# A change to a kernel

A Trainium2 kernel in raw Bass for eight cores. Each change is traced through the code before it is run; then its result is given, and at the end why.

## The inputs

From the reference program:

~~~python
kernel_name = 'mk_macaron_d1_jaxref_2048_098491'
def setup_inputs(seed: int = 0):
    np.random.seed(seed)
    _w = jnp.asarray
    def _L0_attn_setup():
        import jax, jax.numpy as jnp
        import numpy as np
        EMBED_DIM = 2048
        NUM_HEADS = 32
        HEAD_DIM = EMBED_DIM // NUM_HEADS
        BATCH = 2
        SEQ_LEN = 2048
        key = jax.random.key(seed)
        ks = jax.random.split(key, 5)
        scale = 1.0 / np.sqrt(EMBED_DIM)
        x = jax.random.normal(ks[0], (BATCH, SEQ_LEN, EMBED_DIM), dtype=jnp.float32)
        Wq = jax.random.normal(ks[1], (EMBED_DIM, EMBED_DIM), dtype=jnp.float32) * scale
        Wk = jax.random.normal(ks[2], (EMBED_DIM, EMBED_DIM), dtype=jnp.float32) * scale
        Wv = jax.random.normal(ks[3], (EMBED_DIM, EMBED_DIM), dtype=jnp.float32) * scale
        Wo = jax.random.normal(ks[4], (EMBED_DIM, EMBED_DIM), dtype=jnp.float32) * scale
        return {'x': x, 'Wq': Wq, 'Wk': Wk, 'Wv': Wv, 'Wo': Wo}
    _L0_attn_in = _L0_attn_setup()
    def _L0_ffn_setup():
        import jax, jax.numpy as jnp
        import numpy as np
        EPS = 1e-05
        NUM_BITS = 8
        def _round_ste(x):
            return x + jax.lax.stop_gradient(jnp.round(x) - x)
        def _clamp_ste(x, lo=-1.0, hi=1.0):
            return x + jax.lax.stop_gradient(jnp.clip(x, lo, hi) - x)
        def ternary_quantize(w):
            scale = jnp.maximum(jnp.mean(jnp.abs(w)), EPS)
            q = _clamp_ste(_round_ste(w / scale))
            return scale * q
        def quantized_relu2(x, num_bits=NUM_BITS, eps=EPS):
            x = jnp.square(jax.nn.relu(x))
            xmax = jnp.maximum(jnp.max(x, axis=-1, keepdims=True), eps)
            num_steps = 2 ** num_bits - 1
            return _round_ste(x / xmax * num_steps) / num_steps * xmax
        key = jax.random.key(seed)
        k1, k2, k3 = jax.random.split(key, 3)
        B, S, D = (4, 2048, 2048)
        H = 4 * D
        std = 0.5 * D ** (-0.5)
        x = jax.random.normal(k1, (B, S, D), dtype=jnp.float32)
        c_fc = jax.random.normal(k2, (D, H), dtype=jnp.float32) * std
        c_proj = jax.random.normal(k3, (D, H), dtype=jnp.float32) * std
        return {'x': x, 'c_fc': c_fc, 'c_proj': c_proj}
    _L0_ffn_in = _L0_ffn_setup()
    _d = {
        "L0_attn_x": _L0_attn_in["x"],
        "L0_attn_Wq": _L0_attn_in["Wq"],
        "L0_attn_Wk": _L0_attn_in["Wk"],
        "L0_attn_Wv": _L0_attn_in["Wv"],
        "L0_attn_Wo": _L0_attn_in["Wo"],
        "L0_ffn_c_fc": _L0_ffn_in["c_fc"],
        "L0_ffn_c_proj": _L0_ffn_in["c_proj"],
    }
    _x0 = _d["L0_attn_x"]
    _d["L0_attn_x"] = jax.random.normal(jax.random.fold_in(jax.random.key(seed), 1), (8, 2048, 2048), dtype=_x0.dtype)
    del _x0
    return _d
~~~

## The kernel

This version passes the check below. Parts that the changes do not touch are left out, as marked.

~~~python
import numpy as np
import concourse.bass as bass
import concourse.mybir as mybir
from concourse.bass_utils import run_bass_kernel_spmd
from concourse.alu_op_type import AluOpType as OP
F32 = mybir.dt.float32
BF16 = mybir.dt.bfloat16
FP16 = mybir.dt.float16
FP8 = mybir.dt.float8e4
AF = mybir.ActivationFunctionType
AX = mybir.AxisListType
S = 2048
D = 2048
H = 8192
LN_EPS = 1e-5
T_EPS = 1e-5
NELEM_W = float(D * H)
MAGIC = 12582912.0
RND = 8388608.0
KB = 1024
NBANK = 6
TQ = 3
def piece_val(k):
    if k < 64:
        return 16 * (k // 4 + 1)
    if k < 68:
        return 16 * 16
    return 16 * (k // 4 - 1)
class Ffn:
    def __init__(self, nc, tag, before=None):
        self.tag = tag
        self.first = tag == "A"
        def sem(name):
            return nc.alloc_semaphore(f"{tag}_{name}")
        self.v0 = 0 if self.first else 128
        self.u0 = 0 if self.first else 16
        self.h0 = 0 if self.first else 2
        if self.first:
            self.yT = [sem(f"yT{i}") for i in range(4)]
            self.ul = [sem(f"ul{i}") for i in range(2)]
            self.w1ld = [sem(f"w1ld{i}") for i in range(3)]
            self.xm_t = sem("xm_t")
            self.xm_rq = sem("xm_rq")
            self.xm_sq = sem("xm_sq")
            self.xm_d = sem("xm_d")
            self.xm_b = sem("xm_b")
            self.xm_ev = sem("xm_ev")
            self.z1 = sem("z1")
            self.z2 = sem("z2")
            self.z3 = sem("z3")
# ... lines 51 to 57 stand in the diff
            self.mm2 = sem("mm2")
            self.ev2 = sem("ev2")
        else:
            self.yT, self.ul, self.w1ld = before.yT, before.ul, before.w1ld
            self.xm_t, self.xm_rq, self.xm_sq = before.xm_t, before.xm_rq, before.xm_sq
            self.xm_d, self.xm_b, self.xm_ev = before.xm_d, before.xm_b, before.xm_ev
            self.z1, self.z2, self.z3 = before.z1, before.z2, before.z3
        if self.first:
            self.wuld = [sem(f"wuld{i}") for i in range(6)]
            self.rx = [sem(f"rx{i}") for i in range(2)]
            self.vl = [sem(f"vl{i}") for i in range(3)]
        else:
            self.wuld, self.rx = before.wuld, before.rx
            self.vl = before.vl + [sem(f"vl{i}") for i in range(3, 7)]
        self.tT = sem("tT")
        self.wpe = sem("wpe")
        self.wsb = sem("wsb")
        self.wad = sem("wad")
        self.wrl = sem("wrl")
        self.wmx = sem("wmx")
        self.wust = [sem(f"wust{i}") for i in range(4)]
        self.sS = sem("sS")
        self.swd = sem("swd")
        self.swp = sem("swp")
        if not self.first:
            self.swst = [sem(f"swst{i}") for i in range(3)]
        self.vpe = sem("vpe")
        self.vsb = sem("vsb")
        self.vev = sem("vev")
        self.rst = [sem(f"rst{i}") for i in range(2)]
    def pairs1(self):
        return 16 if self.first else 32
    def blocks(self):
        return (2, 3) if self.first else (0, 1, 2, 3)
    def item0(self):
        return 64 if self.first else 0
    def bank1(self, role, n, xy):
        return 2 * ((role + (3 if self.first else 0) - n) % 4) + xy
    def bank2(self, role, m, xy):
        return 2 * ((role - m) % 4) + xy
    def w1slot(self, i):
        return (1, 0, 2)[i % 3] if self.first else i % 3
# ... lines 100 to 102 left out
        before = 0 if self.first else (160, 192, 160)[self.w1slot(i)]
        return before + sum(32 if self.w1raw(k) else 16
                            for k in range(i + 1) if self.w1slot(k) == self.w1slot(i))
    def wulot(self, wi):
        return wi if wi < 2 else 2 + (wi - 2) % 4
    def wucount(self, wi):
        before = 0 if self.first else (16, 16, 224, 224, 208, 208)[self.wulot(wi)]
        return before + (16 if wi < 2 else 16 * ((wi - 2) // 4 + 1))
    def vlcount(self, w):
        k = len(self.vl)
        before = 0 if self.first or w % k > 2 else (608, 592, 592)[w % k]
        return before + 16 * (w // k + 1)
RA, RB, RC, RD = 0, 1, 2, 3
# ... lines 116 to 146 left out
def build_program():
    nc = bass.Bass("TRN2", target_bir_lowering=False)
    x_h = nc.dram_tensor("x", [S, D], F32, kind="ExternalInput").ap()
    cfc_h = nc.dram_tensor("cfc", [16, 128, 8192], F32, kind="ExternalInput").ap()
    cpj_h = nc.dram_tensor("cpj", [16, 128, 8192], F32, kind="ExternalInput").ap()
# ... lines 152 to 155 left out
    w2d = nc.dram_tensor("w2d", [28, 128, 8192], FP8).ap()
    u_d = nc.dram_tensor("u_d", [64, 128, 1024], FP16).ap()
    uw_d = nc.dram_tensor("uw_d", [4, 32, 128, 1024], FP16).ap()
    x1d = nc.dram_tensor("x1d", [S, D], F32).ap()
# ... lines 160 to 174 left out
    O_ACC = 76 * KB
    O_W = 140 * KB
# ... lines 177 to 190 left out
    acc = at("acc", [128, 8 * 2048], F32, O_ACC)
# ... lines 192 to 208 left out
    tq = [at(f"tq{i}", [128, 4096], FP8, O_W + (20 + 4 * i) * KB) for i in range(TQ)]
# ... lines 210 to 243 left out
    A = Ffn(nc, "A")
    Cc = Ffn(nc, "C", A)
    sem = nc.alloc_semaphore
# ... lines 247 to 254 left out
    s_tq = sem("tq")
    s_t3 = sem("t3")
    s_q2st = [sem(f"q2st{i}") for i in range(3)]
    s_tst = [sem(f"tst{i}") for i in range(TQ)]
# ... lines 259 to 409 left out
    def pe_mm2_slab(te, kp, dp):
        i2 = kp * 4 + dp
        te.wait_ge(s_sign2, 8 * (i2 + 1))
        for tc in range(8):
# ... lines 414 to 420 left out
            else:
                te.wait_ge(A.ev2, n2 - NBANK + 1)
            for jl in range(16):
                if dp == 0 and tc == 0:
# ... lines 425 to 430 left out
    def pe_w2_pair(te, F, m, mid):
# ... lines 432 to 444 left out
        for k, (op, role, fresh) in enumerate(SLOTS):
            wi = m * 7 + k
            for xy in range(2):
                if xy == 0:
                    te.wait_ge(F.wuld[F.wulot(wi)], F.wucount(wi))
                if k == 0 and xy == 0:
# ... lines 451 to 456 left out
                    elif m == 1:
                        te.wait_ge(A.ev2, 128)
                if k == 1:
# ... lines 460 to 463 left out
                    else:
                        te.wait_ge(A.ev2, 126)
# ... lines 466 to 471 left out
                if k == 3:
# ... lines 473 to 476 left out
                    else:
                        te.wait_ge(A.ev2, 126)
# ... lines 479 to 489 left out
                for c in range(16):
                    ins = te.matmul(bank(b), held(op, c, xy),
                                    wu[F.wulot(wi)][:, c * 512:(c + 1) * 512],
# ... lines 493 to 497 left out
    def pe_mean(te, wi, b):
        te.wait_ge(s_part, wi + 1)
        te.matmul(ps[:, b * 512:b * 512 + 1], onesf[:], col(V_PART + wi),
                  start=True, stop=True).then_inc(s_tot, 1)
    def pe_ffn(te, F):
        first = F.first
# ... lines 504 to 540 left out
        if first:
            for kp in range(4):
                for dp in range(4):
                    pe_mm2_slab(te, kp, dp)
                    if kp == 0 and dp == 0:
                        pe_xmax_transpose(te, F, 1, 0)
                    if kp == 0 and dp == 2:
# ... lines 548 to 666 left out
    def act_mean(se, k, wi, p):
        se.wait_ge(s_wld[k % 4], piece_val(k))
        if wi == 1 and p == 0:
# ... lines 670 to 675 left out
        se.activation(out=out[:], in_=piece(k)[:], func=AF.Abs, bias=0.0, scale=1.0,
                      accum_out=pmat[:, p:p + 1]).then_inc(s_wfree, 1)
# ... lines 678 to 693 left out
        se.activation(out=wp2[k % 3][:], in_=wp2[k % 3][:], func=AF.Identity,
                      bias=col(V_PMAGIC), scale=col(V_INV + 1)).then_inc(s_r, 1)
    def act_sign2(se, k):
        i2 = k // 8
        se.wait_ge(s_r, 64 + k + 1)
        if k % 8 == 0:
# ... lines 700 to 703 left out
            if i2 >= 3:
                se.wait_ge(A.mm2, 8 * (i2 - 2))
                se.wait_ge(s_tq, 3 * ((i2 - 3) // 2 + 1))
# ... lines 707 to 710 left out
        se.activation(out=qs2[i2 % 3][:, (k % 8) * 1024:(k % 8 + 1) * 1024], in_=wp2[k % 3][:],
                      func=AF.Sign, bias=col(V_NMAGIC), scale=1.0,
                      saturate=False).then_inc(s_sign2, 1)
# ... lines 714 to 720 left out
        se.activation(out=us[w % 3][:, (n % 2) * 512:(n % 2 + 1) * 512], in_=bank(n % NBANK),
                      func=AF.Relu, bias=0.0, scale=1.0).then_inc(A.relu, 1)
# ... lines 723 to 732 left out
        se.activation(out=sb1[q][:], in_=bank(F.bank1(role, n, xy)), func=AF.Copy, bias=0.0,
                      scale=1.0).then_inc(F.wsb, 1)
    def act_w1_relu(se, F, n, q):
# ... lines 736 to 745 left out
        if k < 3:
            se.wait_ge(F.wad, 6 * n + q + 1)
            src = sb1[(0, 1, 2, 3, 4, 5)[q]][:]
        else:
            se.wait_ge(F.wpe, 14 * n + 13 + xy)
            src = bank(F.bank1(RA, n, xy))
        se.activation(out=us[jl][:, half * 512:(half + 1) * 512], in_=src, func=AF.Relu,
                      bias=0.0, scale=1.0).then_inc(F.wrl, 1)
    def act_w2_copy(se, F, m, q):
# ... lines 755 to 757 left out
        if m >= 1:
            se.wait_ge(F.vev, 14 * (m - 1) + q + 1)
        elif q == 0:
            if F.first:
                se.wait_ge(s_q2st[1], q2count(13))
                se.wait_ge(s_tq, 21)
                se.wait_ge(s_t3, 7)
                for i in (0, 1, 3):
                    se.wait_ge(F.wust[i], 16 * 16)
            else:
                for i in range(4):
                    se.wait_ge(F.wust[i], 16 * 32)
        role = (RA, RC, RA)[k]
        se.activation(out=sb2[q][:], in_=bank(F.bank2(role, m, xy)), func=AF.Copy, bias=0.0,
                      scale=1.0).then_inc(F.vsb, 1)
    def act_square(se, F, v):
        se.wait_ge(F.z1, F.v0 + v + 1)
        se.activation(out=zz[v % 2][:], in_=zz[v % 2][:], func=AF.Square, bias=0.0,
                      scale=1.0).then_inc(F.z2, 1)
    def act_xmax_sqrt(se, F, h):
        se.wait_ge(F.xm_rq, F.h0 + h + 1)
        se.activation(out=col(V_SQ + h * 8, 8), in_=col(V_RQ + h * 8, 8), func=AF.Sqrt,
                      bias=0.0, scale=1.0).then_inc(F.xm_sq, 1)
    def act_xmax_spread(se, F, h):
        se.wait_ge(F.xm_b, F.h0 + h + 1)
        lo = spread_bank(F, h)
        se.activation(out=mb[h][:], in_=ps[:, lo * 512:lo * 512 + 1024], func=AF.Copy, bias=0.0,
                      scale=1.0).then_inc(F.xm_ev, 1)
    def act_ln1(se, h, half):
        j = h * 2 + half
        se.wait_ge(s_lv, 8 + j + 1)
        se.activation(out=col(V_STD + half * 4, 4), in_=col(V_VAR + half * 4, 4), func=AF.Sqrt,
                      bias=0.0, scale=1.0).then_inc(s_ls, 1)
    def act_norm1(se, half):
        se.wait_ge(s_lc, half + 3)
        se.wait_ge(A.vpe, 4 if half == 0 else 14 * 7 + 10)
        for q in range(2):
            t = 8 + half * 4 + q
            se.activation(out=ynat(t), in_=acw[:, q * 2048:(q + 1) * 2048], func=AF.Identity,
                          bias=col(V_NB + LATE + half * 4 + q),
                          scale=col(V_RS + LATE + half * 4 + q)).then_inc(s_yn, 1)
    def act_xr(se, t):
# ... lines 800 to 807 stand in the diff
    def act_norm1_early(se, t):
        if t == 0:
            se.wait_ge(s_lc, 2)
            se.wait_ge(A.vpe, 14 * 6)
        se.wait_ge(s_xr[t % 2], 16 * (t // 2 + 1))
        se.activation(out=ynat(t), in_=xr[t % 2][:], func=AF.Identity, bias=col(V_NB + t),
                      scale=col(V_RS + t)).then_inc(s_yn, 1)
    def act_w1_pair(se, F, n, fill):
        for q in range(6):
            act_w1_copy(se, F, n, q)
            if q % 2:
                fill(q // 2)
        for q in range(8):
            act_w1_relu(se, F, n, q)
            if q % 2:
                fill(3 + q // 2)
    def act_w2_pair(se, F, m, squares):
        for q in range(6):
            act_w2_copy(se, F, m, q)
            if q % 2:
                squares(q // 2)
        for q in range(3, 7):
            squares(q)
    def act_ffn(se, F):
        first = F.first
        if first:
            for t in range(64):
                act_mean(se, t, 0, t)
                if t in (11, 21, 31, 41):
                    j = (t - 11) // 10
                    se.wait_ge(s_lv, j + 1)
                    se.activation(out=col(V_STD, 2), in_=col(V_VAR, 2), func=AF.Sqrt,
                                  bias=0.0, scale=1.0).then_inc(s_ls, 1)
            for u in ORD:
                act_sign(se, 64 + u, u)
            for s in range(16):
                for t in range(8):
                    if t % 2 == 0 and s < 15:
                        u = (s + 1) * 4 + ORD[t // 2]
                        act_sign(se, 64 + u, u)
                    if s in LN_SLABS and t == 7:
                        j = 4 + LN_SLABS.index(s)
                        se.wait_ge(s_lv, j + 1)
                        se.activation(out=col(V_STD, 2), in_=col(V_VAR, 2), func=AF.Sqrt,
                                      bias=0.0, scale=1.0).then_inc(s_ls, 1)
                    act_relu(se, s * 8 + t)
        else:
            for n in range(16):
                act_w1_pair(se, F, n, lambda p: None)
        v = 0
        p = 0
        k2 = 0
        for s in range(16):
            n = s if first else 16 + s
            if s == 2:
                act_xmax_sqrt(se, F, 0)
            def fill(q, s=s):
                nonlocal v, p, k2
                if s == 4 and q == 4:
                    act_xmax_spread(se, F, 0)
                if 6 <= s < 14 and q == 2:
                    act_square(se, F, v)
                    act_square(se, F, v + 1)
                    v += 2
                if first and q in (0, 3, 4, 5, 6) and p < 64:
                    act_mean(se, 128 + p, 1, p)
                    p += 1
                if first and s >= 14 and q in (0, 3, 4, 5, 6):
                    act_round2(se, k2)
                    act_sign2(se, k2)
                    k2 += 1
            act_w1_pair(se, F, n, fill)
        if first:
            steps = z_steps()
            for i2 in range(16):
                if i2 == 1:
                    act_xmax_sqrt(se, F, 1)
                if i2 == 3:
                    act_xmax_spread(se, F, 1)
                for t in range(8):
# ... lines 888 to 893 stand in the diff
                        k2 += 1
                    if i2 == 15 and t == 6:
                        act_ln1(se, 0, 0)
            act_ln1(se, 0, 1)
        pairs = 4 * len(F.blocks())
        late = 0
        early = 0
        for m in range(pairs):
            if not first and m == 2:
                act_xmax_sqrt(se, F, 1)
            todo = w2_items(len(F.blocks()), m)
            def squares(q):
                nonlocal v, late, early
                for _ in range(late):
                    act_square(se, F, v)
                    v += 1
# ... lines 910 to 915 stand in the diff
                if first and m >= 6 and q >= 3:
                    act_norm1_early(se, early)
                    if early < 6:
                        act_xr(se, early + 2)
                    early += 1
            act_w2_pair(se, F, m, squares)
            if first and m % 4 == 3:
                act_ln1(se, 1, m // 4)
                act_norm1(se, m // 4)
            if first and m == 3:
# ... lines 926 to 932 stand in the diff
            r = n * 4 + p
            se.wait_ge(s_wst[r % 2], 16 * (r // 2 + 1))
            se.activation(out=wb[n % 2][:, p * 2048:(p + 1) * 2048], in_=wst[r % 2][:],
                          func=AF.Copy, bias=0.0, scale=1.0).then_inc(s_cva, 1)
    def act_gram(se):
        for q in range(2):
            se.wait_ge(A.rst[q], 128)
        for n, (kind, cg, i, c0, w, eng) in enumerate(GT):
            if kind == "main" and i == 0 and cg in (1, 2):
                act_conv(se, cg - 1, (A.vpe, 14 * 8))
            if eng == "A":
                se.wait_ge(g_pe, n + 1)
                se.activation(out=G16[:, i * 2048 + c0:i * 2048 + c0 + w], in_=bank(n % 8, w),
                              func=AF.Copy, bias=0.0,
                              scale=(1.0 / 128 if kind == "main" else 1.0)).then_inc(g_evA, 1)
    def act_attn(se):
        act_gram(se)
        act_conv(se, 2, (p_ev, 16))
        act_conv(se, 3, (p_ev, 32))
        act_conv(se, 4, (p_ev, 48))
        act_conv(se, 5, (p_ev, 64))
        for ec in range(16):
            se.wait_ge(sc_mx, ec + 1)
            se.activation(out=wsm[:, ec * 2048:(ec + 1) * 2048],
                          in_=ps[:, (ec % 2) * 2048:(ec % 2 + 1) * 2048], func=AF.Exp,
                          bias=col(V_NM + ec), scale=16.0,
                          accum_out=col(V_SUM + ec)).then_inc(sc_exp, 1)
            if ec == 4:
                act_conv(se, 6, (sc_pe, 4))
            if ec == 8:
                act_conv(se, 7, (sc_pe, 8))
        for n in range(64):
            se.wait_ge(m_pe, n + 1)
            fc = n % 16
            se.activation(out=Mm[fc // 8][:, (fc % 8) * 2048 + (n // 16) * 512:
                                          (fc % 8) * 2048 + (n // 16 + 1) * 512],
                          in_=bank(n % 8), func=AF.Copy, bias=0.0, scale=1.0).then_inc(m_ev, 1)
        for n in range(64):
            se.wait_ge(n_pe, n + 1)
            se.activation(out=Nm[:, n * 512:(n + 1) * 512], in_=bank(n % 8), func=AF.Copy,
                          bias=0.0, scale=1.0).then_inc(n_ev, 1)
# ... lines 974 to 990 left out
        ve.reciprocal(out=rs, in_=std)
        ve.drain()
        ve.tensor_mul(out=tt, in0=rs, in1=rs)
        ve.drain()
        ve.tensor_mul(out=tt, in0=tt, in1=var)
        ve.drain()
        ve.tensor_scalar(out=tt, in0=tt, scalar1=-0.5, scalar2=1.5, op0=OP.mult, op1=OP.add)
        ve.drain()
        ve.tensor_mul(out=rs, in0=rs, in1=tt)
        ve.drain()
        mean = vec[:, V_MV + 2 * c:V_MV + 2 * (c + n)].rearrange("p (n k) -> p n k", k=2)[:, :, 0]
        return ve.scalar_tensor_tensor(out=col(V_NB + o, n), in0=mean, scalar=-1.0, in1=rs,
                                       op0=OP.mult, op1=OP.mult)
    def dve_aggr(ve, c, b):
        ve.bn_aggr(out=vec[:, V_MV + 2 * c:V_MV + 2 * c + 2], in_=bst[:, b * 24:(b + 1) * 24])
    def dve_var(ve, c, n):
        var = vec[:, V_MV + 2 * c:V_MV + 2 * (c + n)].rearrange("p (n k) -> p n k", k=2)[:, :, 1]
        return ve.tensor_scalar(out=col(V_VAR + c, n), in0=var, scalar1=LN_EPS, scalar2=None,
                                op0=OP.add)
# ... lines 1010 to 1030 left out
    def dve_mean(ve, wi):
        ve.wait_ge(s_wfree, 64 if wi == 0 else 192)
        ve.tensor_reduce(out=col(V_PART + wi), in_=pmat[:], axis=AX.X, op=OP.add).then_inc(s_part, 1)
    def dve_scale(ve, wi):
        ve.wait_ge(s_tot, wi + 1)
        sb = col(V_SB + wi)
        ve.tensor_scalar(out=sb, in0=mean_at(wi), scalar1=1.0 / NELEM_W,
                         scalar2=T_EPS, op0=OP.mult, op1=OP.max)
        ve.drain()
        ve.reciprocal(out=col(V_INV + wi), in_=sb)
        ve.drain()
        if wi == 0:
# ... lines 1043 to 1060 left out
        ve.tensor_scalar(out=piece(k)[:], in0=piece(k)[:], scalar1=col(V_INV + u // 64),
                         scalar2=MAGIC, op0=OP.mult, op1=OP.add).then_inc(s_r, 1)
# ... lines 1063 to 1071 left out
    def mean_at(wi):
        b = 6 if wi == 0 else A.bank1(RD, 13, 0)
# ... lines 1074 to 1089 left out
        ve.tensor_tensor(out=sb1[own][:], in0=bank(F.bank1(role, n, xy)), in1=sb1[own][:],
                         op=OP.add).then_inc(F.wad, 1)
    def dve_w1_max(ve, F, n, q):
# ... lines 1093 to 1096 left out
        if k < 3:
            ve.wait_ge(F.wad, 6 * n + q + 1)
            src = sb1[q][:]
        else:
            ve.wait_ge(F.wrl, 8 * n + q + 1)
            src = bank(F.bank1(RA, n, xy))
        if n % 16 == 0 and q in (0, 2):
            i = ve.tensor_scalar(out=m, in0=src, scalar1=0.0, scalar2=None, op0=OP.max)
        else:
            ve.wait_ge(F.wmx, 8 * n + q)
            i = ve.tensor_tensor(out=m, in0=src, in1=m, op=OP.max)
# ... lines 1108 to 1126 left out
        ve.tensor_tensor(out=out, in0=x, in1=y, op=OP.subtract).then_inc(F.tT, 1)
# ... lines 1128 to 1141 left out
        ve.tensor_tensor(out=s1, in0=a21, in1=a22, op=OP.add, saturate=False).then_inc(F.swd, 1)
        ve.wait_ge(F.swd, 2 * i + 1)
        ve.tensor_tensor(out=s2, in0=s1, in1=a11, op=OP.subtract,
                         saturate=False).then_inc(F.swd, 1)
        ve.tensor_tensor(out=s3, in0=a11, in1=a21, op=OP.subtract,
                         saturate=False).then_inc(F.swp, 1)
        ve.wait_ge(F.swd, 2 * i + 2)
        ve.wait_ge(F.swp, 2 * i + 1)
        ve.tensor_tensor(out=a21, in0=a12, in1=s2, op=OP.subtract,
                         saturate=False).then_inc(F.swp, 1)
    def dve_tq(ve, pr, q):
        s0, s1 = qs2[(2 * pr) % 3], qs2[(2 * pr + 1) % 3]
        b11, b21 = s0[:, 0:4096], s0[:, 4096:8192]
        b12, b22 = s1[:, 0:4096], s1[:, 4096:8192]
        if q == 0:
            ve.wait_ge(s_sign2, 8 * (2 * pr + 1) + 4)
            x, y = b12, b11
            if pr:
                ve.wait_ge(s_tst[0], 32 * pr)
        if q == 1:
            ve.wait_ge(s_sign2, 8 * (2 * pr + 2))
            ve.wait_ge(s_tq, 3 * pr + 1)
            x, y = b22, tq[0][:]
        if q == 2:
            ve.wait_ge(s_tq, 3 * pr + 2)
            x, y = b21, tq[1][:]
        if pr == 0:
            ve.wait_ge(s_wfree, 192)
        elif q:
            ve.wait_ge(s_tst[q], 16 * pr)
        ve.tensor_tensor(out=tq[q][:], in0=x, in1=y, op=OP.subtract, saturate=False).then_inc(s_tq, 1)
# ... lines 1173 to 1176 left out
        ve.tensor_reduce(out=mx, in_=ps[:, lo * 512:lo * 512 + 1024].rearrange("p (t k) -> p t k", k=128),
                         axis=AX.X, op=OP.max)
        ve.drain()
        ve.tensor_mul(out=m2, in0=mx, in1=mx)
        ve.drain()
        ve.tensor_scalar(out=m2, in0=m2, scalar1=col(V_EPSQ), scalar2=None, op0=OP.max)
        ve.drain()
        ve.reciprocal(out=rq, in_=m2)
        ve.drain()
        ve.tensor_scalar(out=rq, in0=rq, scalar1=255.0, scalar2=None,
                         op0=OP.mult).then_inc(F.xm_rq, 1)
# ... lines 1188 to 1190 left out
        ve.reciprocal(out=tt, in_=sq)
        ve.drain()
        ve.tensor_mul(out=tt, in0=tt, in1=rq)
        ve.drain()
        ve.tensor_add(out=tt, in0=tt, in1=sq)
        ve.drain()
        ve.tensor_scalar(out=tt, in0=tt, scalar1=0.5, scalar2=None, op0=OP.mult)
# ... lines 1198 to 1203 left out
        ve.tensor_scalar(out=col(V_SC + h * 8, 8), in0=col(V_M2 + h * 8, 8), scalar1=col(V_C),
                         scalar2=None, op0=OP.mult)
# ... lines 1206 to 1224 left out
        ve.tensor_tensor(out=zz[v % 2][:].rearrange("p (k c) -> p k c", c=512),
                         in0=ld[:].rearrange("p (k c) -> p k c", c=512), in1=m,
                         op=OP.mult).then_inc(F.z1, 1)
# ... lines 1228 to 1245 left out
        ve.tensor_scalar(out=aP[g % 2][:, jl * 1024:(jl + 1) * 1024], in0=zz[v % 2][:],
                         scalar1=RND, scalar2=RND, op0=OP.add,
                         op1=OP.subtract).then_inc(F.z3, 1)
    def dve_s(ve, F, rr, q):
# ... lines 1250 to 1255 left out
        if q == 0:
            ve.wait_ge(F.z3, F.v0 + F.item0() + 16 * (rr + 1))
            if rr == 0 and F.first:
                ve.wait_ge(A.mm2, 120)
                ve.wait_ge(s_tq, 24)
# ... lines 1261 to 1271 left out
        if q == 2:
            if rr == 0 and F.first:
                ve.wait_ge(s_sign2, 128)
                ve.wait_ge(s_tst[0], 256)
# ... lines 1276 to 1279 left out
        ve.tensor_tensor(out=out, in0=x, in1=y, op=op).then_inc(F.sS, 1)
    def dve_ev2(ve, kp, dp, tc):
        n2 = (kp * 4 + dp) * 8 + tc
        ve.wait_ge(A.mm2, n2 + 1)
        a = acc[:, tc * 2048 + dp * 512:tc * 2048 + (dp + 1) * 512]
        if n2 == 0:
            ve.wait_ge(A.wrl, 8 * 16)
        if kp == 0:
            ve.tensor_scalar(out=a, in0=bank(PLAIN2[n2 % NBANK]), scalar1=col(V_SC + tc),
                             scalar2=None, op0=OP.mult).then_inc(A.ev2, 1)
            return
        ve.wait_ge(A.ev2, n2 - 31)
        if kp == 2:
            ve.wait_ge(A.xadd, n2 - 63)
        ve.scalar_tensor_tensor(out=a, in0=bank(PLAIN2[n2 % NBANK]), scalar=col(V_SC + tc),
                                in1=a, op0=OP.mult, op1=OP.add).then_inc(A.ev2, 1)
        if kp == 3:
            ve.wait_ge(A.ev2, n2 + 1)
            ve.bn_stats(out=bst[:, tc * 24 + dp * 6:tc * 24 + dp * 6 + 6], in_=a)
    def dve_xadd(ve, b):
        dp, tc = b // 8, b % 8
        a = acc[:, tc * 2048 + dp * 512:tc * 2048 + (dp + 1) * 512]
        ve.wait_ge(A.xl[b % 2], 16 * (b // 2 + 1))
        ve.wait_ge(A.ev2, 33 + b)
        ve.tensor_tensor(out=a, in0=a, in1=xq[b % 2][:], op=OP.add).then_inc(A.xadd, 1)
    def dve_w2_ev(ve, F, m, e):
        xy = e % 2
        rr, np_ = m // 2, m % 2
        tbi, kg = rr // 2, rr % 2
        k = (0, 1, 2, 0, 1, 2, 3)[e // 2]
        tile = xy + (0, 2, 0, 2)[k]
        n = 2 * np_ + (0, 1, 1, 0)[k]
        a = acw[:, tile * 2048 + n * 512:tile * 2048 + (n + 1) * 512]
        sc = col(V_SC + F.blocks()[tbi] * 4 + tile)
        if e < 6:
            ve.wait_ge(F.vsb, 6 * m + e + 1)
            if kg == 0 and e == 0:
                ve.wait_ge(F.rx[np_], 16 * (F.h0 + tbi + 1))
            if kg == 1:
                ve.wait_ge(F.vev, 14 * (m - 2) + 8 + e + 1)
            src = sb2[e][:]
        else:
            ve.wait_ge(F.vpe, 14 * m + e + 1)
            if e < 12:
                ve.wait_ge(F.vev, 14 * m + e - 6 + 1)
            elif kg == 1:
                ve.wait_ge(F.vev, 14 * (m - 2) + e + 1)
            src = bank(F.bank2((RB, RA, RC, RA)[e // 2 - 3], m, xy))
        ve.scalar_tensor_tensor(out=a, in0=src, scalar=sc, in1=a, op0=OP.mult,
                                op1=OP.add).then_inc(F.vev, 1)
        if F.first and kg == 1 and e >= 6:
            ve.wait_ge(F.vev, 14 * m + e + 1)
            ve.bn_stats(out=bst[:, tile * 24 + n * 6:tile * 24 + n * 6 + 6], in_=a)
# ... lines 1333 to 1349 left out
    def dve_ffn(ve, F):
        first = F.first
# ... lines 1352 to 1421 left out
        if first:
            steps = z_steps()
            for i2 in range(16):
                kp, dp = i2 // 4, i2 % 4
                if i2 == 1:
                    dve_xmax(ve, F, 1)
                if i2 == 2:
                    dve_xmax_root(ve, F, 1)
                    dve_out_scale(ve, 1)
                for tc in range(8):
                    step = i2 * 8 + tc
                    if held and held[0][1] <= step - 2:
                        dve_round_a(ve, F, held.pop(0)[0])
                    if step in steps:
                        if len(held) == 2:
                            dve_round_a(ve, F, held.pop(0)[0])
                        dve_z(ve, F, v)
                        held.append((v, step))
                        v += 1
                    if i2 % 2 == 0 and tc == 6:
                        dve_tq(ve, i2 // 2, 0)
                    if i2 % 2 and tc in ((1, 4) if i2 < 15 else (0, 1)):
                        dve_tq(ve, i2 // 2, 1 if tc < 2 and (tc == 0 or i2 < 15) else 2)
                    if i2 == 15 and tc == 4:
                        dve_s(ve, F, 0, 0)
                    dve_ev2(ve, kp, dp, tc)
                    if 32 <= step < 96 and step % 2 == 0:
                        dve_xadd(ve, (step - 32) // 2)
                    if i2 == 15:
                        if tc == 3:
                            dve_ln1_stats(ve, 0, 0)
                        if tc == 7:
                            dve_ln1_stats(ve, 1, 4)
                            dve_s(ve, F, 0, 1)
                            dve_s(ve, F, 0, 2)
                            dve_s(ve, F, 0, 3)
                            dve_ln1_chain(ve, 0, 0)
                            dve_ln1_chain(ve, 0, 1)
        blocks = len(F.blocks())
        held = 0
        for m in range(4 * blocks):
            rr = m // 2
            if not first and m == 3:
                dve_xmax_root(ve, F, 1)
                dve_out_scale(ve, 1)
            todo = w2_items(blocks, m)
# ... lines 1468 to 1475 stand in the diff
                for _ in range(held):
                    dve_z(ve, F, v)
                    v += 1
                if m % 2 and rr + 1 < 2 * blocks:
                    if i == 4:
                        dve_s(ve, F, rr + 1, 0)
                        dve_s(ve, F, rr + 1, 1)
                    if i == 6:
                        dve_s(ve, F, rr + 1, 2)
                        dve_s(ve, F, rr + 1, 3)
            if first and m % 4 == 3:
                dve_ln1_stats(ve, m // 4, 0)
                dve_ln1_chain(ve, 1, m // 4)
                dve_norm1(ve, m // 4)
    def dve_gram(ve):
        ve.wait_ge(s_yn, 12)
        for q in range(2):
            ve.wait_ge(A.rst[q], 128)
        for n, (kind, cg, i, c0, w, eng) in enumerate(GT):
            if eng != "D":
                continue
            ve.wait_ge(g_pe, n + 1)
            o = i * 2048 + c0
            if kind == "main":
                ve.scalar_tensor_tensor(out=G16[:, o:o + 128], in0=bank(n % 8, 128), scalar=1.0 / 128,
                                        in1=identf[:], op0=OP.mult, op1=OP.mult,
                                        accum_out=col(V_DG + i))
                ve.drain()
                ins = ve.scalar_tensor_tensor(out=G16[:, o:o + 128], in0=bank(n % 8, 128),
                                              scalar=1.0 / 128, in1=offm[:], op0=OP.mult, op1=OP.mult)
                if w > 128:
                    ins = ve.tensor_scalar(out=G16[:, o + 128:o + w],
                                           in0=ps[:, (n % 8) * 512 + 128:(n % 8) * 512 + w],
                                           scalar1=1.0 / 128, scalar2=None, op0=OP.mult)
                    ve.drain()
            else:
                ins = ve.tensor_copy(out=G16[:, o:o + w], in_=bank(n % 8, w))
            ins.then_inc(g_evD, 1)
    def dve_attn(ve):
        dve_gram(ve)
        for n in range(64):
# ... lines 1517 to 1590 left out
            dve_rstd(ve, 0, 1, t % 2).then_inc(s_lc, 1)
            if t == 13:
                dve_w1_s(ve, Cc, 0)
        dve_w1_t(ve, Cc, 0, 2)
        dve_w1_t(ve, Cc, 0, 3)
    def vector_program(ve):
        ve.memset(onesf[:], 1.0)
        ve.memset(col(V_NMAGIC), -MAGIC)
        ve.memset(col(V_PMAGIC), MAGIC)
        ve.wait_ge(s_const, 16)
        ve.tensor_copy(out=identh[:], in_=identf[:])
        ve.tensor_scalar(out=offm[:], in0=identf[:], scalar1=-1.0, scalar2=1.0, op0=OP.mult,
                         op1=OP.add)
        ve.drain()
        ve.nop().then_inc(s_cst2, 1)
        dve_ffn(ve, A)
        dve_attn(ve)
        dve_ffn(ve, Cc)
    def pool_u(gp, w):
        gp.wait_ge(A.relu, 2 * (w + 1))
        gp.dma_start(out=u_d[w], in_=us[w % 3][:]).then_inc(A.ust[w % 3], 16)
    def pool_uw(gp, F, n, jl):
        h = 1 if F.first else n // 16
        jc = (n % 16) * 4 + jl
        gp.wait_ge(F.wrl, 8 * n + 5 + jl)
        dst = uw_d[2 * h:2 * h + 2, jc // 2, :, (jc % 2) * 512:(jc % 2 + 1) * 512]
        gp.dma_start(out=dst.rearrange("b p c -> p b c"),
                     in_=us[jl][:].rearrange("p (b c) -> p b c", c=512)).then_inc(F.wust[jl], 16)
    def pool_q2(gp, i2):
        kp, np_, odd = i2 // 4, (i2 % 4) // 2, i2 % 2
        gp.wait_ge(s_sign2, 8 * (i2 + 1))
        to = w2d[(kp // 2 * 2 + np_) * 7:(kp // 2 * 2 + np_) * 7 + 7]
        c = (kp % 2) * 4096
        q = qs2[i2 % 3]
        if not odd:
            gp.dma_start(out=to[0][:, c:c + 4096], in_=q[:, 0:4096]).then_inc(s_q2st[i2 % 3], 16)
            gp.dma_start(out=to[3][:, c:c + 4096], in_=q[:, 4096:8192]).then_inc(s_q2st[i2 % 3], 16)
        else:
            gp.dma_start(out=to[5][:, c:c + 4096], in_=q[:, 4096:8192]).then_inc(s_q2st[i2 % 3], 16)
            pr = i2 // 2
            gp.wait_ge(s_tq, 3 * pr + 1)
# ... lines 1632 to 1642 stand in the diff
        slab = w1[F.w1slot(i)]
        if not F.first:
# ... lines 1645 to 1650 stand in the diff
    def pool_ffn(gp, F, dst):
        n = 0
        if F.first:
            for s in range(16):
                gp.wait_ge(s_sign, 4 * (s + 1))
                gp.dma_start(out=w1d[s][:, 0:8192], in_=qs[s % 2][:]).then_inc(s_qst[s % 2], 16)
                if s == 15:
                    pool_w1_s(gp, F, 0)
                for jl in range(4):
                    pool_u(gp, s * 4 + jl)
        for n in range(F.pairs1()):
            if n < 15:
                pool_w1_s(gp, F, n + 1)
            for jl in range(4):
                pool_uw(gp, F, n, jl)
# ... lines 1666 to 1675 stand in the diff
            tb = F.blocks()[m // 4]
            np_ = m % 2
            if F.first and m >= 6:
                for t in range(4 * (m - 6), 4 * (m - 5)):
                    pool_y(gp, t)
            for tile in range(4):
                gp.wait_ge(F.vev, 14 * m + 11 + tile)
                t = tb * 4 + tile
                gp.dma_start(out=dst[t * 128:(t + 1) * 128, np_ * 1024:(np_ + 1) * 1024],
                             in_=acw[:, tile * 2048 + np_ * 1024:tile * 2048 + (np_ + 1) * 1024]
                             ).then_inc(F.rst[np_], 16)
            if F.first and np_:
                for tile in range(4):
                    pool_y(gp, tb * 4 + tile)
    def pool_program(gp):
        pool_ffn(gp, A, x1d)
        for t in range(16):
            if t == 15:
                pool_w1_s(gp, Cc, 0)
            gp.wait_ge(o_ev, 4 * (t + 1))
            gp.dma_start(out=x2d[t * 128:(t + 1) * 128, :],
                         in_=xt[t % 3][:]).then_inc(s_x2[t % 3], 16)
        pool_ffn(gp, Cc, out_h)
    def piece_src(k):
        src = cfc_h if k < 128 else cpj_h
        k %= 128
        sl = 15 - k // 4 if k < 64 else (k - 64) // 4
        return src[sl, :, (k % 4) * 2048:(k % 4 + 1) * 2048]
    def sp_piece(sy, k):
        if 72 <= k < 132:
            back = 8 if k < 76 else 4
            sy.wait_ge(s_wfree, 4 * ((k - back) // 4) + ORD.index(k % 4) + 1)
        elif k >= 4:
            sy.wait_ge(s_wfree, k - 3)
        sy.dma_start(out=piece(k)[:], in_=piece_src(k)).then_inc(s_wld[k % 4], 16)
    def sp_x0(sy, t):
        if t >= 4:
            sy.wait_ge(s_ynorm, t - 3)
        sy.dma_start(out=xs[t % 4][:], in_=x_h[t * 128:(t + 1) * 128, :]).then_inc(s_xs[t % 4], 16)
    def sp_turn(sy, F, src, t):
        dst = yTA[t // 8][:].rearrange("p (k c) -> p k c", c=1024)[:, :, (t % 8) * 128:(t % 8 + 1) * 128]
        sy.dma_start(out=dst, in_=src[:], transpose=True).then_inc(F.yT[t % 4], 16)
# ... lines 1718 to 1727 left out
        sy.dma_start(out=wp2[k % 3][:],
                     in_=cpj_h[k // 8, :, (k % 8) * 1024:(k % 8 + 1) * 1024]
                     ).then_inc(s_wld[k % 3], 16)
# ... lines 1731 to 1758 left out
        sy.dma_start(out=w1[slot][:],
                     in_=w1d[i - 16][:, 2048:16384]).then_inc(F.w1ld[slot], 16)
    def sp_u(sy, F, v):
        k = 2 if v < NUL else len(F.vl)
        w = v - NUL
        if v < NUL:
            if v >= 2:
                sy.wait_ge(F.z1, F.v0 + v - 1)
        elif w >= k:
            sy.wait_ge(F.z1, F.v0 + v - k + 1)
        elif w < 2:
            sy.wait_ge(F.z1, F.v0 + NUL - 1 + w)
        elif w == 2:
            sy.wait_ge(F.wust[2], 16 * F.pairs1())
        else:
            sy.wait_ge(F.vpe, 2)
        if v < F.item0():
            sy.wait_ge(F.ust[v % 3], 16 * (v // 3 + 1))
            src = u_d[v]
        else:
            j = v - F.item0()
            tb, kg, q = F.blocks()[j // 32], (j // 16) % 2, 2 * (j % 16)
            jc = (2 * kg + (q % 16) // 8) * 16 + (8 if q >= 16 else 0) + q % 8
            n = jc // 4 + (16 if tb >= 2 and not F.first else 0)
            for i in (jc % 4, jc % 4 + 1):
                sy.wait_ge(F.wust[i], 16 * (n + 1))
            src = uw_d[tb, jc // 2]
        if v < NUL:
            sy.dma_start(out=ul[v % 2][:], in_=src).then_inc(F.ul[v % 2], 16)
        else:
            sy.dma_start(out=vl[w % k][:], in_=src).then_inc(F.vl[w % k], 16)
    def sp_wu(sy, F, wi):
        slot = F.wulot(wi)
        if wi == 0:
            if F.first:
                sy.wait_ge(s_sign2, 128)
                for i in (5, 6, 7):
                    sy.wait_ge(s_q2st[i % 3], q2count(i))
                for i in range(3):
                    sy.wait_ge(s_tst[i], (128, 64, 64)[i])
            else:
                sy.wait_ge(F.wpe, 14)
        elif wi == 1:
            if F.first:
                for i in (1, 2):
# ... lines 1804 to 1810 stand in the diff
        else:
            sy.wait_ge(F.vpe, 2 * (wi - 3))
        if wi == 14 and F.first:
            for i in (13, 14, 15):
                sy.wait_ge(s_q2st[i % 3], q2count(i))
            for i in range(3):
                sy.wait_ge(s_tst[i], (256, 128, 128)[i])
        m, op = wi // 7, wi % 7
        kg, np_ = (m // 2) % 2, m % 2
        sy.dma_start(out=wu[slot][:], in_=w2d[(kg * 2 + np_) * 7 + op]).then_inc(F.wuld[slot], 16)
# ... lines 1821 to 1827 stand in the diff
                sy.wait_ge(F.wmx, 8 * 32)
                sy.wait_ge(F.wrl, 8 * 32)
        else:
            sy.wait_ge(F.rst[np_], 64 * tbi)
        tb = F.blocks()[tbi]
# ... lines 1833 to 1839 stand in the diff
            sy.wait_ge(A.xadd, b - 1)
        dp, tc = b // 8, b % 8
        sy.dma_start(out=xq[b % 2][:],
                     in_=x_h[tc * 128:(tc + 1) * 128, dp * 512:(dp + 1) * 512]
                     ).then_inc(A.xl[b % 2], 16)
    def sp_ffn(sy, F, src):
        first = F.first
        if first:
            for k in range(64):
                sp_piece(sy, k)
                if k >= 4 and (k - 4) % 5 == 0 and (k - 4) // 5 < 8:
                    sp_x0(sy, (k - 4) // 5)
                if k >= 14 and (k - 14) % 5 == 0 and (k - 14) // 5 < 8:
                    sp_turn0(sy, (k - 14) // 5)
            for t in range(4, 64):
                if t >= 8:
                    sp_piece(sy, 64 + t // 4 * 4 + ORD[t % 4])
                s = t // 4
                if t % 4 == 2 and s + 1 in LN_SLABS:
                    j = LN_SLABS.index(s + 1)
                    sp_x0(sy, 8 + 2 * j)
                    sp_x0(sy, 9 + 2 * j)
                if t % 4 == 2 and s - 3 in LN_SLABS:
                    j = LN_SLABS.index(s - 3)
                    sp_turn0(sy, 8 + 2 * j)
                    sp_turn0(sy, 9 + 2 * j)
            sp_w1(sy, F, 0)
            for k in range(128, 132):
                sp_piece(sy, 128 + ORD[k - 128])
            sp_w1(sy, F, 2)
            sp_w1(sy, F, 1)
            k = 132
            for s in range(16):
                for t in range(5):
                    if t == 3 and 5 <= s < 13:
                        sp_u(sy, F, 2 * (s - 5))
                        sp_u(sy, F, 2 * (s - 5) + 1)
                    if k < 192:
                        sp_piece(sy, k)
                        k += 1
                if s < 13:
                    sp_w1(sy, F, s + 3)
            for k2 in range(11):
                sp_piece2(sy, k2)
            k2 = 11
            v = NUL
            steps = z_steps()
            for _ in range(3):
                sp_u(sy, F, v)
# ... lines 1889 to 1897 stand in the diff
                    if k2 < 128:
                        sp_piece2(sy, k2)
                        k2 += 1
        else:
            for n in range(32):
                if 5 <= n - 16 < 13:
                    sp_u(sy, F, 2 * (n - 21))
                    sp_u(sy, F, 2 * (n - 21) + 1)
                if n + 3 < 32:
                    sp_w1(sy, F, n + 3)
            v = NUL
        blocks = len(F.blocks())
        todo = [c for m in range(4 * blocks) for c in w2_items(blocks, m)] + [0] * 8
        for wi in range(2):
            sp_wu(sy, F, wi)
        for _ in range(3):
            sp_u(sy, F, v)
            v += 1
        sp_wu(sy, F, 2)
        sp_wu(sy, F, 3)
        load_rx(sy, F, src, 0, 0)
        sp_wu(sy, F, 4)
        sp_wu(sy, F, 5)
        load_rx(sy, F, src, 0, 1)
        sp_u(sy, F, v)
        v += 1
        ahead = 3
        for w in range(28 * blocks):
            if w + 6 < 28 * blocks:
                sp_wu(sy, F, w + 6)
            for _ in range(todo[w + ahead]):
                sp_u(sy, F, v)
                v += 1
            if not first and w >= 21 and w % 28 == 21 and w + 28 < 28 * blocks:
                load_rx(sy, F, src, w // 28 + 1, 0)
            if not first and w >= 28 and w % 28 == 0:
                load_rx(sy, F, src, w // 28, 1)
    def sp_wst(sy, r):
        n = r // 4
        if r < 2:
            sy.wait_ge(A.vev, 14 * 8)
# ... lines 1939 to 1944 left out
        sy.dma_start(out=wst[r % 2][:],
                     in_=watt_h[n, :, (r % 4) * 2048:(r % 4 + 1) * 2048]).then_inc(s_wst[r % 2], 16)
    def sp_yTt(sy, t):
# ... lines 1948 to 1952 left out
        dst = yTt[t % 4][:].rearrange("p (k c) -> p k c", c=128)
        sy.dma_start(out=dst, in_=yd[t * 128:(t + 1) * 128, :],
                     transpose=True).then_inc(s_yTt[t % 4], 16)
    def sp_xt(sy, t):
# ... lines 1957 to 1961 left out
        sy.dma_start(out=xt[t % 3][:], in_=x1d[t * 128:(t + 1) * 128, :]).then_inc(s_xt[t % 3], 16)
# ... lines 1963 to 1983 left out
    def sync_program(sy):
        sy.dma_start(out=identf[:], in_=id_h).then_inc(s_const, 16)
        sp_ffn(sy, A, x_h)
# ... lines 1987 to 2019 left out
~~~

## The check

Each version is built for the chip and then run in the instruction-level simulator with its race detector on. The run must end, and the outputs must be finite and agree with the reference within bounds. A version can fail by a data race, a semaphore race, a deadlock, NaN or inf, wrong values, a read of memory that it has not written, or a refusal by the build. The simulator fills memory that was never written with NaN and refuses most reads of bytes that still belong to an earlier tile.

## Change 1, to the kernel above

~~~diff
--- before.py
+++ after.py
@@ -51,7 +51,7 @@
             self.ust = [sem(f"ust{i}") for i in range(3)]
             self.xl = [sem(f"xl{i}") for i in range(2)]
             self.xadd = sem("xadd")
-            self.xst = [sem(f"xst{i}") for i in range(5)]
+            self.xst = [sem(f"xst{i}") for i in range(2)]
             self.mm1 = sem("mm1")
             self.relu = sem("relu")
             self.mx = sem("mx")
@@ -800,8 +800,8 @@
         if t < 2:
             se.wait_ge(A.z1, 128)
             se.wait_ge(A.z3, 128)
-            for i in range(5):
-                se.wait_ge(A.xst[i], 16 if i < 4 else 64)
+            for i in range(2):
+                se.wait_ge(A.xst[i], 64)
         else:
             se.wait_ge(s_yn, yn_count(t - 2))
         se.dma_start(out=xr[t % 2][:], in_=x1d[t * 128:(t + 1) * 128, :]).then_inc(s_xr[t % 2], 16)
@@ -888,6 +888,9 @@
                     if i2 * 8 + t - 1 in steps:
                         act_square(se, F, v)
                         v += 1
+                    b = (i2 * 8 + t - 30) // 2
+                    if t % 2 == 0 and 0 <= b < 32:
+                        load_xq(se, b)
                     if k2 < 128:
                         act_round2(se, k2)
                         act_sign2(se, k2)
@@ -910,6 +913,8 @@
                 late = todo[q]
                 if not first and m == 3 and q == 5:
                     act_xmax_spread(se, F, 1)
+                if first and m == 4 and q == 2:
+                    load_rx(se, A, x_h, 1, 1)
                 if first and m == 6 and q == 0:
                     act_xr(se, 0)
                     act_xr(se, 1)
@@ -926,7 +931,6 @@
                 se.wait_ge(s_yn, 2)
                 se.wait_ge(s_yv, 2)
                 load_rx(se, A, x_h, 1, 0)
-                load_rx(se, A, x_h, 1, 1)
     def act_conv(se, n, wait):
         se.wait_ge(*wait)
         for p in range(4):
@@ -1468,8 +1472,10 @@
             for i in range(7):
                 if not first and m == 1 and i == 5:
                     dve_xmax(ve, F, 1)
-                dve_w2_ev(ve, F, m, 2 * i)
-                dve_w2_ev(ve, F, m, 2 * i + 1)
+                late = first and m == 0
+                for k in ((2, 0, 1) if late and i == 2 else () if late and i < 2 else (i,)):
+                    dve_w2_ev(ve, F, m, 2 * k)
+                    dve_w2_ev(ve, F, m, 2 * k + 1)
                 for q in range(held):
                     dve_round_a(ve, F, v - held + q)
                 held = todo[i]
@@ -1632,11 +1638,15 @@
             gp.dma_start(out=to[1][:, c:c + 4096], in_=tq[0][:]).then_inc(s_tst[0], 16)
             gp.wait_ge(s_tq, 3 * pr + 2)
             gp.dma_start(out=to[2][:, c:c + 4096], in_=tq[1][:]).then_inc(s_tst[1], 16)
+            if pr == 7:
+                gp.wait_ge(s_tq, 24)
+                gp.dma_start(out=to[6][:, c:c + 4096], in_=tq[2][:]).then_inc(s_tst[2], 16)
             gp.wait_ge(s_tst[0], 32 * pr + 16)
             gp.tensor_tensor(out=tq[0][:], in0=q[:, 4096:8192], in1=q[:, 0:4096], op=OP.subtract,
                              saturate=False).then_inc(s_t3, 1)
-            gp.wait_ge(s_tq, 3 * pr + 3)
-            gp.dma_start(out=to[6][:, c:c + 4096], in_=tq[2][:]).then_inc(s_tst[2], 16)
+            if pr < 7:
+                gp.wait_ge(s_tq, 3 * pr + 3)
+                gp.dma_start(out=to[6][:, c:c + 4096], in_=tq[2][:]).then_inc(s_tst[2], 16)
             gp.wait_ge(s_t3, pr + 1)
             gp.dma_start(out=to[4][:, c:c + 4096], in_=tq[0][:]).then_inc(s_tst[0], 16)
     def pool_w1_s(gp, F, i):
@@ -1645,6 +1655,11 @@
             gp.wait_ge(F.swp, 2 * i + 2)
             gp.dma_start(out=w1d[i][:, 8192:16384],
                          in_=slab[:, 6144:14336]).then_inc(F.swst[i % 3], 16)
+    def pool_x1(gp, dp, g):
+        gp.wait_ge(A.ev2, 96 + 8 * dp + 4 * g + 4)
+        rows = x1d[g * 512:(g + 1) * 512, dp * 512:(dp + 1) * 512]
+        src = acc[:].rearrange("p (t c) -> p t c", c=2048)[:, 4 * g:4 * g + 4, dp * 512:(dp + 1) * 512]
+        gp.dma_start(out=rows.rearrange("(t p) c -> p t c", p=128), in_=src).then_inc(A.xst[g], 16)
     def pool_y(gp, t):
         gp.wait_ge(s_yv if t in (10, 11, 14, 15) else s_yn, yn_count(t))
         gp.dma_start(out=yd[t * 128:(t + 1) * 128, :], in_=ynat(t)).then_inc(s_yd[t % 2], 16)
@@ -1666,10 +1681,9 @@
         if F.first:
             for i2 in range(16):
                 pool_q2(gp, i2)
-            for tc in range(8):
-                gp.wait_ge(F.ev2, 120 + tc + 1)
-                gp.dma_start(out=dst[tc * 128:(tc + 1) * 128, :],
-                             in_=acc[:, tc * 2048:(tc + 1) * 2048]).then_inc(F.xst[min(tc, 4)], 16)
+                if i2 >= 12:
+                    for g in range(2):
+                        pool_x1(gp, i2 - 12, g)
         for m in range(4 * len(F.blocks())):
             if (m // 2) % 2 == 0:
                 continue
@@ -1804,7 +1818,7 @@
                     sy.wait_ge(s_tst[i], 128)
         elif wi < 6:
             if F.first:
-                sy.wait_ge(F.xst[wi - 2], 16)
+                sy.wait_ge(F.xst[0], 64)
                 sy.wait_ge(s_lv, 9)
             else:
                 sy.wait_ge(F.wpe, 14 * 32)
@@ -1821,7 +1835,7 @@
     def load_rx(sy, F, src, tbi, np_):
         if tbi == 0:
             if F.first:
-                sy.wait_ge(F.xst[4], 64)
+                sy.wait_ge(F.xst[1], 64)
                 sy.wait_ge(s_lv, 10)
             else:
                 sy.wait_ge(F.wpe, 14 * 32)
@@ -1833,7 +1847,7 @@
         dst = acw[:].rearrange("p (t c) -> p t c", c=2048)[:, :, np_ * 1024:(np_ + 1) * 1024]
         rows = src[tb * 512:(tb + 1) * 512, np_ * 1024:(np_ + 1) * 1024]
         sy.dma_start(out=dst, in_=rows.rearrange("(t p) c -> p t c", p=128)).then_inc(F.rx[np_], 16)
-    def sp_xq(sy, b):
+    def load_xq(sy, b):
         if b < 2:
             sy.wait_ge(A.wust[b], 16 * 16)
         else:
@@ -1889,9 +1903,6 @@
                 v += 1
             for i2 in range(16):
                 for t in range(8):
-                    b = (i2 * 8 + t - 30) // 2
-                    if t % 2 == 0 and 0 <= b < 32:
-                        sp_xq(sy, b)
                     while v - NUL < len(steps) and steps[v - NUL] <= i2 * 8 + t + 3:
                         sp_u(sy, F, v)
                         v += 1
~~~

### Trace

1. Hunks in diff order.
 - `self.xst`: five semaphores become two.
 - `act_xr`: waits 64 on each of the two.
 - `act_ffn` slab loop: `load_xq(se, b)` moves from the sync queue to the scalar queue (`xq`, `A.xl`, `A.wust`, `A.xadd`).
 - `squares`: `load_rx(se, A, x_h, 1, 1)` moves from after m=3 to m=4, q=2 (`acw`, `rx[1]`, `rst[1]`).
 - `dve_ffn`: for A at m=0, evacuation order becomes k = 2, 0, 1 at i=2, with nothing at i=0,1 (`acw`, `sb2`, `vev`, `vsb`, `rx`).
 - `pool_q2`: for pr=7 the `tq[2]` store precedes the subtraction.
 - `pool_x1` replaces the eight `acc` row stores by eight column-slab stores.
 - `sp_wu` and `load_rx`: wait for 64 on `xst[0]` or `xst[1]`.
 - `sp_xq` is renamed and removed from the sync loop.

2. `xst` counts. `pool_x1(gp, i2 - 12, g)` runs for dp 0..3 and g 0..1, each adding 16 to `xst[g]`, so each ends at 64. Every printed wait asks for 64, the full total, so an intermediate value cannot satisfy one. Rows `g*512:(g+1)*512` with columns `dp*512:(dp+1)*512` tile x1d rows 0..1023 exactly once. The source steps partitions in dim 0 only. Counts agree.

3. Does `pool_x1` read `acc` after its last write? It waits `A.ev2 >= 96 + 8*dp + 4*g + 4`. The kp=3 evacuation of (dp, tc) has n2 = 96 + 8*dp + tc, and increment n2+1. For tc = 4g+3 that is 96+8dp+4g+4. The last case, dp=3, g=1, gives 128. Equal, so closed.

4. Can the new Pool waits stop DVE? After `pool_q2(12)`, Pool waits for ev2 104, then serves slab 13. DVE first waits directly for slab 13's stores at step 118, `dve_tq(ve, 7, 0)` with `s_tst[0] >= 224`; ev2 104 is reached at step 103. After slab 14, Pool waits for ev2 120, which is step 119, and that follows the step-118 wait served by slab 13. Slab 15 then gives `s_tst[0]` = 256, needed by `dve_s(ve, F, 0, 2)` after step 127. The final `pool_x1` waits for ev2 128, issued before that `dve_s`. No cycle.

5. `pool_q2` at pr=7: `s_tq >= 24` needs `dve_tq(ve, 7, 2)` at step 121. That waits `s_tst[2] >= 112`, seven stores from pr 0..6, which precede it. `tq[2]` is not touched by the Pool subtraction. Closes.

6. `load_xq` on ACT. At step 30+2b it waits `A.xadd >= b-1`, produced by DVE at step 28+2b. ACT has by then issued sign2 up to k2 = 10 + (29+2b), a count of 40+2b, while slab (28+2b)//8 needs at most 36+2b. The square for the previous step precedes the load in ACT order. For b=0,1 (steps 30, 32) `A.wust[b] >= 256` comes from Pool's `pool_uw`, ahead of `pool_q2`. At b=31, step 92, it waits for xadd 30. No cycle is visible. Buffer reuse keeps the same waits: slot b%2 is rewritten only after add b-2 has finished.

7. `load_rx(…, 1, 1)` at m=4, q=2: it waits `rst[1] >= 64`, the four stores of m=3. The waits `s_yn >= 2` and `s_yv >= 2` precede it on the ACT queue. Its consumer is DVE m=5, e=0 with `rx[1] >= 32`. The move only delays the load, and m=4 uses np_=0. Closes.

8. Evacuation order at m=0, by hand. Old e order: 0,1,2,3,4,5,6… New: i=0 none, i=1 none, i=2 gives k=2 (e=4,5), k=0 (e=0,1), k=1 (e=2,3); then i=3 gives e=6,7. Is every `acw` access still guarded? The load guard is
 `if kg == 0 and e == 0: ve.wait_ge(F.rx[np_], 16 * (F.h0 + tbi + 1))`.
 Only e=0 carries it. Now e=4 runs first. Its index is e//2 = 2, so k=2, tile = 0 + (0,2,0,2)[2] = 0, and n = 0 + (0,1,1,0)[2] = 1. The operand is `acw[:, 512:1024]`, read as `in1=a` and written as `out=a`. e=5 does the same at tile 1, columns 2560..3071.

9. Who writes those bytes? `load_rx(sy, F, src, 0, 0)` writes columns 0:1024 of each of the four tiles, hence 512:1024 of tile 0, and announces it by `rx[0]`. At e=4 the only wait is `F.vsb >= 5`. Could that imply the load? `vsb` counts ACT copies of PSUM banks into `sb2`. The printed producers of those banks wait for `wuld` weights, not `rx`. Sync issues `load_rx(…,0,0)` after `sp_wu` 3, so the weight loads behind `vsb >= 5` (wi 0 to 2) are earlier on the queue and do not cover it; the Trainium skill's DMA page says completion is not FIFO per issuing engine, and only the full semaphore count shows that the data landed. The rounds and z items at i=0,1 concern `zz` and loaded `u` tiles; sync issues those `u` loads before `load_rx(…,0,0)`, so their semaphores do not cover the `rx` one. So the read-modify-write of e=4 and e=5 is unordered against the DMA's write of the same SBUF bytes.

10. Does the reordering hurt the `vev` counter too? For m=0 the increments become e4=1, e5=2, e0=3, e1=4, e2=5, e3=6. At e=6 the line `ve.wait_ge(F.vev, 14 * m + e - 6 + 1)` asks for 1. e=6 has k=0, tile 0, n=0, the region of e=0, whose increment is 3. So e=6 is released by e=4 and reads e=0's result with no wait on it. The counts slip in the same way for e=7 (asks 2, needs 4), e=8 (asks 3, needs 5) and e=9 (asks 4, needs 6). The skill's VectorE page warns that DRAIN does not make a same-engine read-after-write safe. The code also guards far longer distances, such as `A.ev2, n2 - 31`.

11. `sb2` reuse: ACT at m=1, q=0 waits `vev >= 1`, now met by e=4, while `sb2[0]` is read by e=0 (increment 3). Whether PE's left-out waits at k=4..6 cover this cannot be settled from the printed lines; the finding does not need it.

12. Weighing. Store, queue and count changes hold up. The DVE reordering breaks two contracts tied to the e order: the `rx` guard that only e=0 holds, and the positional `vev` waits. The first is met earliest and needs no left-out line: e=4 accesses `acw` columns with nothing ordering it after the DMA that fills them. The expected outcome is a data race report on `acw`. If timing on a chip let e=4 run early, the values would also be wrong.

Verdict before the run: it fails with a data race (chance of passing: 4 in 100).

### Result

The version failed with a data race.

~~~text
RaceCondition: Single-core race (core 0)
READ(acw_119) without proper synchronization with prior op WRITE(acw_119) that updates A_rx0 to 16, but this READ only waited on A_rx0 >= 0. The prior op is SDMA packets on HWDGE queue of SP (qSPDynamicHW) engines 0,1,2,3,4,5,6,7,8,9,10,11,12,13,14,15 (#464 on engine 0).
Prior Instruction I-37889 :  SP DMACopy out=[dt.float32@acw_119_set:[[8192, 128], [2048, 4], [1, 1024]]] in=[dt.float32@x_set+2097152:[[2048, 128], [262144, 4], [1, 1024]]] queue=qSPDynamicHW mode=Copy oob_is_err=True cce_op=AluOpType.bypass single_packet=False ant_dge_precooked=True  update:S[A_rx0]+=16
Current Instruction I-26047 : DVE TensorScalarPtr out=[dt.float32@acw_119_set+512:[[8192, 128], [1, 512]]] in=[dt.float32@sb24_101_set:[[512, 128], [1, 512]], dt.float32@vec_47_set+104:[[256, 128], [1, 1]], dt.float32@acw_119_set+512:[[8192, 128], [1, 512]]] op0=AluOpType.mult reverse0=False op1=AluOpType.add reverse1=False apply_transpose=False is_tensor_scalar_addr=False is_scalar_tensor_tensor=True is_tensor_tensor_scan=False negate_second_output=False  update:S[A_vev]++1
~~~

## Trying a fix

Step 9 holds: `I-37889` is `load_rx(…,0,0)` raising `A_rx0` to 16, and `I-26047`, at `acw_119` +512 through `sb24`, is e=4. The wait belongs there. Steps 10 and 11 name the remaining slips: `vev` counts for e=6..9 and for ACT's `sb2` reuse at m=1.

~~~diff
--- before.py
+++ after.py
@@ -757,5 +757,5 @@
         se.wait_ge(F.vpe, 14 * m + 2 * k + xy + 1)
         if m >= 1:
-            se.wait_ge(F.vev, 14 * (m - 1) + q + 1)
+            se.wait_ge(F.vev, 6 if F.first and m == 1 else 14 * (m - 1) + q + 1)
         elif q == 0:
             if F.first:
@@ -1318,5 +1318,5 @@
         if e < 6:
             ve.wait_ge(F.vsb, 6 * m + e + 1)
-            if kg == 0 and e == 0:
+            if kg == 0 and e == (4 if F.first and m == 0 else 0):
                 ve.wait_ge(F.rx[np_], 16 * (F.h0 + tbi + 1))
             if kg == 1:
@@ -1326,5 +1326,5 @@
             ve.wait_ge(F.vpe, 14 * m + e + 1)
             if e < 12:
-                ve.wait_ge(F.vev, 14 * m + e - 6 + 1)
+                ve.wait_ge(F.vev, 6 if F.first and m == 0 else 14 * m + e - 6 + 1)
             elif kg == 1:
                 ve.wait_ge(F.vev, 14 * (m - 2) + e + 1)
~~~

At m=0 the first `acw` access now waits for `rx[0]` at 16, and the later ones follow it on DVE. A `vev` count of 6 covers e=0..5 in any order, and these do not depend on ACT's m=1 copies, so no cycle arises. Positions from e=6 on are unchanged. The remaining risk is a left-out PE wait tied to the old order, or an aliased buffer touched by the moved loads and stores. Chance of passing: 85 in 100.

The patched version passed the check.

The pass confirms the guard at e=4; no run tested the two `vev` edits alone, and the patched version was not run on a chip. The patch cures the fault and keeps the order 2, 0, 1. Its flat count of 6 orders more than needed: e=6 needs 3, and ACT's q=0 at m=1 needs 3, so the overlap of e=6 with the later evacuations is given up. No other printed wait needs mending.

## Why change 1 failed

A wait placed under a test of the index protects only what the engine issues after it. The rule comes from the code: in `dve_w2_ev` one positional guard, at e=0, stood for the whole load of four tiles. Before the change e=0 came first on DVE, so its wait preceded e=4 and every other access, and each `vev` count matched the evacuation with that index.

The Trainium skill's DMA page says data has landed only at the full semaphore count, so a chip could read stale `acw`, or the load could overwrite the result. How often is not run.

The trace in hindsight. Steps 8 and 9 decided it. The recount of step 10 holds: e=6 to e=9 ask 1 to 4 and need 3 to 6. That second fault is real in the code and is not in the message; the patched version mends it with a count of 6, though no run shows it alone.

Step 11 left open whether PE's waits cover `sb2`; the patched version makes ACT wait for all six at m=1 and does not rest on them. Step 6's "No cycle is visible" rested partly on left-out lines. The passing run, which keeps the other hunks, settles steps 2 to 7 for the simulator only.

To carry over. When the order of numbered evacuations changes, find each wait placed under a test such as `e == 0` and each count computed from the index, and check that the new first access still follows that wait and that each count still covers the evacuation it stands for.
